# Splitting the end-node fetch of the message phase between indirect gathers and single-row loads, with a separate staging area and a Vector loop unrolled by eight

A Trainium2 kernel in raw Bass, reviewed for correctness before it was run.

## The reference

~~~python
import numpy as np
import jax
import jax.numpy as jnp
def _softmax(x, axis=-1):
    return jax.nn.softmax(x, axis=axis)
def _gelu(x):
    return jax.nn.gelu(x, approximate=True)
def _silu(x):
    return jax.nn.silu(x)
def _sigmoid(x):
    return jax.nn.sigmoid(x)
def _layernorm(x, axis=-1, eps=1e-05):
    m = jnp.mean(x, axis=axis, keepdims=True)
    v = jnp.var(x, axis=axis, keepdims=True)
    return (x - m) / jnp.sqrt(v + eps)
def _scatter_add(tgt, idx, src, axis=0):
    return tgt.at[idx].add(src)
def _segment_sum(src, seg, n):
    return jax.ops.segment_sum(src, seg, n)
kernel_name = 'mk_gnn_preln_d1_gnn_r32_8821ce'
def setup_inputs(seed: int=0):
    np.random.seed(seed)
    _w = jnp.asarray
    def _rec_inputs():
        import jax
        import jax.numpy as jnp
        _gk = jax.random.key(seed)
        x = -0.000202 + 1 * jax.random.normal(jax.random.fold_in(_gk, 1), (50000, 128), jnp.float32)
        src = jax.random.randint(jax.random.fold_in(_gk, 2), (25000,), 0, 50000, jnp.int32)
        dst = jnp.minimum((50000 * jax.random.uniform(jax.random.fold_in(_gk, 3), (25000,)) ** 2.0).astype(jnp.int32), 49999)
        _o = jnp.argsort(dst, stable=True)
        src = src[_o]
        dst = dst[_o]
        edge_attr_32 = 0.000196303 + 1.00016 * jax.random.normal(jax.random.fold_in(_gk, 11), (25000, 32), jnp.float32)
        return (x, src, dst, edge_attr_32)
    x, src, dst, edge_attr_32 = _rec_inputs()
    def _L0_gnn_setup():
        import jax, jax.numpy as jnp
        import numpy as np
        N = 50000
        E = 25000
        NODE_DIM = 128
        EDGE_DIM = 32
        HIDDEN = 128
        def _linear_params(key, fan_in, fan_out):
            kw, kb = jax.random.split(key)
            bound = 1.0 / np.sqrt(fan_in)
            W = jax.random.uniform(kw, (fan_in, fan_out), minval=-bound, maxval=bound, dtype=jnp.float32)
            b = jax.random.uniform(kb, (fan_out,), minval=-bound, maxval=bound, dtype=jnp.float32)
            return (W, b)
        key = jax.random.key(seed)
        ks = jax.random.split(key, 7)
        h = jax.random.normal(ks[0], (N, NODE_DIM), dtype=jnp.float32)
        edge_index = jax.random.randint(ks[1], (2, E), 0, N, dtype=jnp.int64)
        edge_attr = jax.random.normal(ks[2], (E, EDGE_DIM), dtype=jnp.float32)
        Wm1, bm1 = _linear_params(ks[3], 2 * NODE_DIM + EDGE_DIM, HIDDEN)
        Wm2, bm2 = _linear_params(ks[4], HIDDEN, HIDDEN)
        Wu1, bu1 = _linear_params(ks[5], NODE_DIM + HIDDEN, HIDDEN)
        Wu2, bu2 = _linear_params(ks[6], HIDDEN, NODE_DIM)
        return {'h': h, 'edge_attr': edge_attr, 'Wm1': Wm1, 'bm1': bm1, 'Wm2': Wm2, 'bm2': bm2, 'Wu1': Wu1, 'bu1': bu1, 'Wu2': Wu2, 'bu2': bu2, 'edge_index': edge_index}
    _L0_gnn_all = _L0_gnn_setup()
    _L0_gnn_in = {k: v for k, v in _L0_gnn_all.items() if k in ('Wm1', 'bm1', 'Wm2', 'bm2', 'Wu1', 'bu1', 'Wu2', 'bu2')}
    del _L0_gnn_all
    return {'x': x, 'src': src, 'dst': dst, 'edge_attr_32': edge_attr_32, 'L0_gnn_Wm1': _L0_gnn_in['Wm1'], 'L0_gnn_bm1': _L0_gnn_in['bm1'], 'L0_gnn_Wm2': _L0_gnn_in['Wm2'], 'L0_gnn_bm2': _L0_gnn_in['bm2'], 'L0_gnn_Wu1': _L0_gnn_in['Wu1'], 'L0_gnn_bu1': _L0_gnn_in['bu1'], 'L0_gnn_Wu2': _L0_gnn_in['Wu2'], 'L0_gnn_bu2': _L0_gnn_in['bu2']}
def reference(x, src, dst, edge_attr_32, L0_gnn_Wm1, L0_gnn_bm1, L0_gnn_Wm2, L0_gnn_bm2, L0_gnn_Wu1, L0_gnn_bu1, L0_gnn_Wu2, L0_gnn_bu2):
    import jax
    import jax.numpy as jnp
    def _L0_gnn_ref(h, edge_attr, Wm1, bm1, Wm2, bm2, Wu1, bu1, Wu2, bu2, edge_index):
        import jax, jax.numpy as jnp
        import numpy as np
        N = 50000
        E = 25000
        NODE_DIM = 128
        EDGE_DIM = 32
        HIDDEN = 128
        def _linear_params(key, fan_in, fan_out):
            kw, kb = jax.random.split(key)
            bound = 1.0 / np.sqrt(fan_in)
            W = jax.random.uniform(kw, (fan_in, fan_out), minval=-bound, maxval=bound, dtype=jnp.float32)
            b = jax.random.uniform(kb, (fan_out,), minval=-bound, maxval=bound, dtype=jnp.float32)
            return (W, b)
        src = edge_index[0]
        dst = edge_index[1]
        msg_input = jnp.concatenate([h[src], h[dst], edge_attr], axis=-1)
        x = jax.nn.relu(msg_input @ Wm1 + bm1)
        messages = jax.nn.relu(x @ Wm2 + bm2)
        agg = jax.ops.segment_sum(messages, dst, num_segments=N)
        update_input = jnp.concatenate([h, agg], axis=-1)
        u = jax.nn.relu(update_input @ Wu1 + bu1)
        h_new = h + (u @ Wu2 + bu2)
        return h_new
    edge_index = jnp.stack([src, dst])
    h = jnp.maximum(_layernorm(x, axis=-1), 0.0)
    x = x + _L0_gnn_ref(h, edge_attr_32, L0_gnn_Wm1, L0_gnn_bm1, L0_gnn_Wm2, L0_gnn_bm2, L0_gnn_Wu1, L0_gnn_bu1, L0_gnn_Wu2, L0_gnn_bu2, edge_index)
    return x
_drawn_inputs = setup_inputs
def setup_inputs(seed=0):
    import zlib
    import numpy as np
    out = dict(_drawn_inputs(seed))
    spreads = {}
    factors = {'edge_attr_32': 8.0,
     'L0_gnn_Wm1': 6.792,
     'L0_gnn_bm1': 25.389,
     'L0_gnn_Wm2': 4.96,
     'L0_gnn_bm2': 33.164,
     'L0_gnn_bu1': 6.228,
     'L0_gnn_bu2': 4.107}
    for name, (base, spread) in spreads.items():
        noise = np.random.default_rng([zlib.crc32(name.encode()), seed]).standard_normal(out[name].shape)
        drawn = base * np.exp(spread * noise) if base else spread * noise
        out[name] = jnp.asarray(drawn.astype(out[name].dtype))
    for name, factor in factors.items():
        out[name] = (out[name] * factor).astype(out[name].dtype)
    return out
~~~

## The kernel before

This version passed the check below.

Parts that the change does not touch are left out, as marked.

~~~python
from contextlib import ExitStack
import numpy as np
import concourse.bass as bass
from concourse import mybir
F32 = mybir.dt.float32
F32R = mybir.dt.float32r
I32 = mybir.dt.int32
ALU = mybir.AluOpType
ACT = mybir.ActivationFunctionType
AX_X = mybir.AxisListType.X
P = 128
N, E, D, DE = 50000, 25000, 128, 32
W = 4 * P
STEPS = -(-E // W)
ET = 4 * STEPS
SPARE = 3
GROUPS = -(-N // W)
LAST = N - W
NEW = (GROUPS - 1) * W
EPS = 1e-5
STAT = 10
TABLE = 18
AHEAD = 3
assert GROUPS == 2 * STEPS and (NEW - LAST) % 4 == 0
def run_steps(eng, total, first, last, unroll, body):
    first, last = -(-first // unroll) * unroll, last // unroll * unroll
    for s in range(first):
        body(s, s % unroll, s // unroll)
    with eng.Fori(first // unroll, last // unroll) as use:
        for slot in range(unroll):
            body(use * unroll + slot, slot, use)
    for s in range(last, total):
        body(s, s % unroll, s // unroll)
def at_least(s, k):
    return not isinstance(s, int) or s >= k
def below(s, k):
    return not isinstance(s, int) or s < k
def build(nc, x, ends, dst_rows, dst_cols, edge_t, wm1, bm1, wm2, bm2, wu1, bu1, wu2, bu2, out):
    with ExitStack() as ctx:
        def sb(name, shape, dt=F32, on=ctx):
            return on.enter_context(nc.sbuf_tensor(name, shape, dt))
        def ps(name, shape, dt=F32):
            return ctx.enter_context(nc.psum_tensor(name, shape, dt))
        def sem(name):
            return ctx.enter_context(nc.semaphore(name))
        hu_d = nc.dram_tensor("hu_scratch", (GROUPS, P, W), F32).ap()
        xh_d = nc.dram_tensor("xh_scratch", (GROUPS, P, W), F32).ap()
        ext_d = nc.dram_tensor("extremes_scratch", (2, ET), F32).ap()
        rng_d = nc.dram_tensor("ranges_scratch", (GROUPS, 2), I32).ap()
        w_src, w_dst, w_msg = sb("w_src", [P, D]), sb("w_dst", [P, D]), sb("w_msg", [P, D])
# ... lines 51 to 57 left out
        place, ones = sb("place", [P, 4]), sb("ones", [P, 1])
        ranges = sb("ranges", [1, GROUPS * 2], I32)
        msgs = sb("msgs", [P, ET + SPARE, D])
        hu_i, xh_i = sb("hu_i", [P, 4, W]), sb("xh_i", [P, 4, W])
        ht = sb("ht", [P, 2, 4, W])
        xh_o = sb("xh_o", [P, 2, 2, W])
        banks = [ps(f"bank{i}", [P, W]) for i in range(8)]
        s_w = sem("weights_loaded")
        s_idx = sem("indices_loaded")
        s_cst = sem("constants_made")
        s_pre = sem("table_steps")
        s_ext = sem("extremes_moved")
        s_rng = sem("ranges_moved")
        s_xn = [sem(f"nodes_loaded{i}") for i in range(4)]
        s_ed = [sem(f"edges_loaded{i}") for i in range(4)]
        s_xg = [sem(f"ends_gathered{i}") for i in range(4)]
        s_last = [sem(f"last_ends_gathered{t}") for t in range(8)]
        s_made = sem("gathers_issued")
        s_stat = sem("stat")
        s_sd = sem("sd_ready")
        s_zv = sem("z_by_vector")
        s_za = sem("z_by_scalar")
        s_xs, s_xh = sem("x_and_h_summed"), sem("xh_ready")
        s_tre, s_trn = sem("ends_transposed"), sem("nodes_transposed")
        s_hte, s_htn = sem("ht_of_ends_ready"), sem("ht_of_nodes_ready")
        s_hus, s_hu = sem("wh_summed"), sem("wh_ready")
        s_m1, s_m2, s_msg = sem("m1_summed"), sem("m2_summed"), sem("msg_summed")
        s_m1t, s_m2t, s_msgs = sem("m1t_ready"), sem("m2t_ready"), sem("msgs_ready")
        s_sto = [sem(f"scratch_stored{i}") for i in range(2)]
        s_ldh = [sem(f"hu_loaded{i}") for i in range(4)]
# ... lines 88 to 100 left out
        def load_hu(sp, g, slot):
            sp.dma_start(hu_i[:, slot, :], hu_d[g]).then_inc(s_ldh[slot], 16)
        def load_xh(sp, g, slot):
            sp.dma_start(xh_i[:, slot, :], xh_d[g]).then_inc(s_ldx[slot], 16)
        class EdgeTiles:
            def __init__(self, eng, name):
                self.eng = eng
                self.regs = [eng.alloc_register(f"{name}_range{i}") for i in range(8)]
                self.count = eng.alloc_register(f"{name}_count")
                self.in_pair = [eng.alloc_register(f"{name}_in_pair{i}") for i in range(2)]
            def begin(self):
                self.eng.reg_mov(self.count, 0)
# ... lines 113 to 119 left out
            def wait_for_slot(self, pair):
                count = self.in_pair[pair]
                self.eng.wait_ge(s_used[pair], self.eng.snap(count, min_val=1, max_val=GROUPS * ET))
                self.eng.reg_add(count, count, 1)
            def visit(self, g, slot, regular, more, before=None):
                eng = self.eng
                if slot == 0 and at_least(g, 1):
# ... lines 127 to 133 left out
                with eng.If(hi > lo + 2):
                    more(lo + 2, 8 + slot, None)
                    with eng.If(hi > lo + 3):
                        with eng.Fori(lo + 3, hi, 4) as k:
                            more(k, 12, 0)
                            more(k + 1, 13, 0)
                            with eng.If(hi > k + 2):
                                more(k + 2, 14, 1)
                                more(k + 3, 15, 1)
                regular(lo + 1, 2 * slot + 1, 1)
        with ExitStack() as one:
            xg = sb("xg", [P, 4, 8, D], on=one)
            xn = sb("xn", [P, 4, 8, D], on=one)
            zn = sb("zn", [P, 2, 8, D], on=one)
            edge = sb("edge", [DE, 4, W], on=one)
            ident = sb("ident", [P, P], on=one)
            ends_all = sb("ends_all", [P, STEPS, 8], I32, on=one)
            dst_i = sb("dst_i", [P, ET + SPARE], I32, on=one)
            minus_i = sb("minus_i", [P, GROUPS], I32, on=one)
            rows_i = sb("rows_i", [ET // 2, 2, P], I32, on=one)
            ext = sb("ext", [ET // 2, 2, 2], on=one)
            base_i = sb("base_i", [GROUPS, 1], I32, on=one)
            first, last = sb("first", [GROUPS, 1], on=one), sb("last", [GROUPS, 1], on=one)
            lo_f, hi_f = sb("lo_f", [GROUPS, 1], on=one), sb("hi_f", [GROUPS, 1], on=one)
            rng_i = sb("rng_i", [GROUPS, 2], I32, on=one)
            bn = sb("bn", [P, 2, 16, 6], on=one)
            pair, diff = sb("pair", [P, 16, 2], on=one), sb("diff", [P, 16], on=one)
            sq, var, sd = (sb(n, [P, 16], on=one) for n in ("sq", "var", "sd"))
            r0, r1, r2 = (sb(n, [P, 16], on=one) for n in ("r0", "r1", "r2"))
            eps = sb("eps", [P, 1], on=one)
            rstd, shift = (sb(n, [P, 2, 16], on=one) for n in ("rstd", "shift"))
            m1t, m2t = sb("m1t", [P, W], on=one), sb("m2t", [P, W], on=one)
            spare = zn[:, 0, :, :].rearrange("p t d -> p (t d)")
            ext_all = spare[:, 0:2 * ET].rearrange("p (a k) -> p a k", a=2)
            up_f, down_f = spare[:, 2 * ET:3 * ET], spare[:, 3 * ET:4 * ET]
            spare = zn[:, 1, :, :].rearrange("p t d -> p (t d)")[0:GROUPS]
            reaches, hit = spare[:, 0:ET], spare[:, ET:2 * ET]
            ahead, behind = spare[:, 2 * ET:3 * ET], spare[:, 3 * ET:4 * ET]
            rows_f = xh_o[0:ET // 2, 0, 0, 0:2 * P].rearrange("q (k e) -> q k e", k=2)
            node_i = xh_o[:, 0, 1, :].bitcast(I32)
            up_i, down_i = xh_o[:, 1, 0, 0:ET].bitcast(I32), xh_o[:, 1, 0, ET:2 * ET].bitcast(I32)
            p_tr, (p_m1, p_m2, p_msg, p_hu) = banks[0:4], banks[4:8]
            def load_nodes(eng, s, slot):
                if below(s, STEPS - 1):
                    eng.dma_start(xn[:, slot].rearrange("p (h j) d -> p h (j d)", h=2),
                                  x[bass.ds(s * 2 * W, 2 * W), :].rearrange("(h p j) d -> p h (j d)", h=2, p=P)
                                  ).then_inc(s_xn[slot], 16)
                else:
                    for h, row in enumerate((s * 2 * W, LAST)):
                        eng.dma_start(xn[:, slot, 4 * h:4 * h + 4],
                                      x[row:row + W, :].rearrange("(p j) d -> p j d", p=P)).then_inc(s_xn[slot], 16)
            def load_edges(eng, s, slot):
                eng.dma_start(edge[:, slot], edge_t[:, bass.ds(s * W, W)]).then_inc(s_ed[slot], 16)
            def store_hu(eng, s, half):
                eng.wait_ge(s_htn, 2 * (s + 1))
                eng.wait_ge(s_hu, 2 * (s + 1))
                eng.dma_start(hu_d[bass.ds(2 * s, 2)].rearrange("g p f -> p g f"), ht[:, half, 2:4]
                              ).then_inc(s_sto[half], 16)
            def store_xh(eng, s, half):
                eng.wait_ge(s_xh, 2 * (s + 1))
                eng.dma_start(xh_d[bass.ds(2 * s, 2)].rearrange("g p f -> p g f"), xh_o[:, half]
                              ).then_inc(s_sto[half], 16)
            def sync_1(sp):
                sp.dma_start(ends_all[:], ends).then_inc(s_idx, 16)
                sp.dma_start(rows_i[:], dst_rows).then_inc(s_ext, 16)
                load_nodes(sp, 0, 0)
                sp.dma_start(dst_i[:], dst_cols).then_inc(s_ext, 16)
                sp.dma_start(b_m1[:], bm1).then_inc(s_w, 16)
                sp.dma_start(b_m2[:], bm2).then_inc(s_w, 16)
                sp.dma_start(b_u1[:], bu1).then_inc(s_w, 16)
                sp.wait_ge(s_pre, 3)
                for a in range(2):
                    sp.dma_start(ext_d[a].rearrange("(q k) -> q k", k=2), ext[:, a, :]).then_inc(s_ext, 16)
                load_nodes(sp, 1, 1)
                load_edges(sp, 0, 0)
                sp.wait_ge(s_ext, 64)
                for a in range(2):
                    sp.dma_start(ext_all[:, a, :], ext_d[a].partition_broadcast(P)).then_inc(s_ext, 16)
                for to, of in ((w_src, wm1[0:D]), (w_dst, wm1[D:2 * D]), (w_edge, wm1[2 * D:2 * D + DE]), (w_msg, wm2),
                               (w_ua, wu1[D:2 * D])):
                    sp.dma_start(to[:], of).then_inc(s_w, 16)
                load_edges(sp, 1, 1)
                load_nodes(sp, 2, 2)
                load_edges(sp, 2, 2)
                load_nodes(sp, 3, 3)
                load_edges(sp, 3, 3)
                for to, of in ((w_uh, wu1[0:D]), (w_out, wu2), (b_out, bu2)):
                    sp.dma_start(to[:], of).then_inc(s_w, 16)
                sp.wait_ge(s_pre, TABLE)
                sp.dma_start(rng_d, rng_i[:]).then_inc(s_rng, 16)
                sp.wait_ge(s_rng, 16)
                sp.dma_start(ranges[:], rng_d.rearrange("(o g) c -> o (g c)", o=1)).then_inc(s_rng, 16)
                for half in range(2):
                    sp.wait_ge(s_sto[half], 32)
                for t in range(8):
                    sp.wait_ge(s_last[t], 16)
                for g in range(4):
                    load_hu(sp, g, g)
                    load_xh(sp, g, g)
                store_hu(sp, STEPS - 1, (STEPS - 1) % 2)
                store_xh(sp, STEPS - 1, (STEPS - 1) % 2)
            def gpsimd_1(pool, tiles):
                pool.iota(base_i[:], [[0, 1]], base=0, channel_multiplier=W).then_inc(s_cst, 1)
                pool.iota(up_i, [[1, ET]], base=1, channel_multiplier=0).then_inc(s_cst, 1)
                pool.iota(down_i, [[-1, ET]], base=ET, channel_multiplier=0).then_inc(s_cst, 1)
                pool.iota(node_i, [[1, 4], [4, P]], base=0, channel_multiplier=0).then_inc(s_cst, 1)
                pool.iota(minus_i[:], [[-W, GROUPS]], base=0, channel_multiplier=0).then_inc(s_cst, 1)
                pool.memset(ident[:], 0.0).then_inc(s_cst, 1)
                pool.memset(msgs[:, ET:, :], 0.0).then_inc(s_cst, 1)
                pool.memset(eps[:], EPS).then_inc(s_cst, 1)
                pool.wait_ge(s_idx, 16)
                for s in range(STEPS):
                    slot, use = s % 4, s // 4
                    if s >= 4:
                        pool.wait_ge(s_tre, 2 * (s - 3))
                    for t in range(8):
                        n = 8 * s + t
                        if n >= AHEAD:
                            pool.wait_ge(s_made, n - AHEAD + 1)
                        pool.indirect_dma_start(
                            xg[:, slot, t, :], None, x,
                            bass.IndirectOffsetOnAxis(ap=ends_all[:, s, t:t + 1], axis=0), engine_sem=s_made
                            ).then_inc(s_xg[slot] if s < STEPS - 1 else s_last[t], 16)
                    if s == 0:
                        pool.wait_ge(s_cst, 6)
                        pool.affine_select(out=ident[:], in_=ident[:], compare_op=ALU.not_equal, fill=1.0, base=0,
                                           pattern=[[-1, P]], channel_multiplier=1).then_inc(s_cst, 1)
            def start_table(dve, did):
                dve.wait_ge(s_ext, 32)
                did(dve.tensor_copy(rows_f, rows_i[:]))
                did(dve.tensor_reduce(ext[:, 0, :], rows_f, AX_X, ALU.min), False)
                did(dve.tensor_reduce(ext[:, 1, :], rows_f, AX_X, ALU.max), False)
                did(dve.tensor_copy(dst_f[:], dst_i[:]), False)
                dve.wait_ge(s_cst, 5)
                did(dve.tensor_copy(node[:], node_i), False)
# ... lines 269 to 271 left out
                did(dve.memset(minus_base[:, GROUPS - 1:GROUPS], -float(LAST)), False)
                did(dve.tensor_scalar(first[:], base_i[:], float(LAST), None, ALU.min), False)
                did(dve.tensor_scalar(last[:], base_i[:], float(LAST), float(W - 1), ALU.min, ALU.add))
            def finish_table(dve, did):
                dve.wait_ge(s_ext, 96)
                did(dve.tensor_scalar(reaches, ext_all[0:GROUPS, 1, :], first[:], None, ALU.is_ge))
                did(dve.scalar_tensor_tensor(out=hit, in0=ext_all[0:GROUPS, 0, :], scalar=last[:],
                                             in1=reaches, op0=ALU.is_le, op1=ALU.mult))
# ... lines 280 to 282 left out
                did(dve.tensor_reduce(lo_f[:], behind, AX_X, ALU.max))
                did(dve.tensor_scalar(r0[0:GROUPS, 0:1], lo_f[:], 2.0, None, ALU.max))
                dve.tensor_scalar(rng_i[:, 0:1], r0[0:GROUPS, 0:1], -1.0, float(ET), ALU.mult, ALU.add)
                did(dve.tensor_scalar(r1[0:GROUPS, 0:1], r0[0:GROUPS, 0:1], -1.0, float(ET + 2), ALU.mult, ALU.add))
                did(dve.tensor_tensor(rng_i[:, 1:2], r1[0:GROUPS, 0:1], hi_f[:], ALU.max))
            def vector_1(dve, tiles):
                steps = [0]
                def did(ins, wait=True):
                    steps[0] += 1
                    ins.then_inc(s_pre, 1)
                    if wait:
                        dve.wait_ge(s_pre, steps[0])
                start_table(dve, did)
                def stat_of_nodes(s, slot, t):
                    return dve.bn_stats(bn[:, slot % 2, 8 + t, :], xn[:, slot, t, :])
                def stat_of_ends(s, slot, use):
                    if below(s, STEPS - 1):
                        dve.wait_ge(s_xg[slot], 128 * use + 128)
                    for t in range(8):
                        if not below(s, STEPS - 1):
                            dve.wait_ge(s_last[t], 16)
                        ins = dve.bn_stats(bn[:, (slot + 1) % 2, t, :], xg[:, slot, t, :])
                    ins.then_inc(s_stat, 1)
                def statistics(s, slot, between):
                    half = slot % 2
                    of = slice(0 if at_least(s, 1) else 8, 16 if below(s, STEPS) else 8)
                    if at_least(s, 2):
                        dve.wait_ge(s_za, 2 * (s - 1))
                        dve.wait_ge(s_zv, 2 * (s - 2))
                    dve.wait_ge(s_stat, STAT * s + 1)
                    dve.tensor_tensor(pair[:, of], bn[:, half, of, 1:3], bn[:, half, of, 4:6], ALU.add).then_inc(s_stat, 1)
                    dve.tensor_tensor(diff[:, of], bn[:, half, of, 1], bn[:, half, of, 4], ALU.subtract
                                      ).then_inc(s_stat, 1)
                    between(0)
                    dve.wait_ge(s_stat, STAT * s + 3)
                    dve.scalar_tensor_tensor(out=sq[:, of], in0=diff[:, of], scalar=0.25, in1=diff[:, of], op0=ALU.mult,
                                             op1=ALU.mult).then_inc(s_stat, 1)
                    between(1)
                    dve.wait_ge(s_stat, STAT * s + 4)
                    dve.scalar_tensor_tensor(out=var[:, of], in0=pair[:, of, 1], scalar=1.0 / D, in1=sq[:, of], op0=ALU.mult,
                                             op1=ALU.add).then_inc(s_stat, 1)
                    for i in range(2, 6):
                        between(i)
                    dve.wait_ge(s_sd, s + 1)
                    dve.reciprocal(r0[:, of], sd[:, of]).then_inc(s_stat, 1)
                    between(6)
                    dve.wait_ge(s_stat, STAT * s + 6)
                    dve.scalar_tensor_tensor(out=r1[:, of], in0=r0[:, of], scalar=-0.5, in1=r0[:, of], op0=ALU.mult,
                                             op1=ALU.mult).then_inc(s_stat, 1)
                    between(7)
                    dve.wait_ge(s_stat, STAT * s + 7)
                    dve.scalar_tensor_tensor(out=r2[:, of], in0=var[:, of], scalar=EPS, in1=r1[:, of], op0=ALU.add,
                                             op1=ALU.mult).then_inc(s_stat, 1)
                    between(8)
                    dve.wait_ge(s_stat, STAT * s + 8)
                    dve.scalar_tensor_tensor(out=rstd[:, half, of], in0=r2[:, of], scalar=1.5, in1=r0[:, of], op0=ALU.add,
                                             op1=ALU.mult).then_inc(s_stat, 1)
                    between(9)
                    dve.wait_ge(s_stat, STAT * s + 9)
                    dve.scalar_tensor_tensor(out=shift[:, half, of], in0=pair[:, of, 0], scalar=-0.5, in1=rstd[:, half, of],
                                             op0=ALU.mult, op1=ALU.mult).then_inc(s_stat, 1)
                    between(10)
                    between(11)
                def x_plus_h(s, slot, h):
                    half = slot % 2
                    dve.tensor_tensor(xh_o[:, half, h, :].rearrange("p (j d) -> p j d", j=4),
                                      zn[:, half, 4 * h:4 * h + 4, :], xn[:, slot, 4 * h:4 * h + 4, :], ALU.add
                                      ).then_inc(s_xs, 1)
                def add_b_out(s, slot, h):
                    dve.wait_ge(s_xs, 2 * s + h + 1)
                    dve.tensor_tensor(xh_o[:, slot % 2, h, :], xh_o[:, slot % 2, h, :], b_out[:], ALU.add
                                      ).then_inc(s_xh, 1)
                def normalise(s, slot):
                    dve.wait_ge(s_stat, STAT * (s + 2))
                    half = (slot + 1) % 2
                    for t in range(8):
                        ins = dve.tensor_scalar(xg[:, slot, t, :], xg[:, slot, t, :], rstd[:, half, t:t + 1],
                                                shift[:, half, t:t + 1], ALU.mult, ALU.add)
                        if t % 4 == 3:
                            ins.then_inc(s_zv, 1)
                def body(s, slot, use):
                    prev, after = (slot - 1) % 4, (slot + 1) % 4
                    if not at_least(s, 1):
                        dve.wait_ge(s_xn[0], 16)
                        for t in range(8):
                            ins = stat_of_nodes(0, 0, t)
                        ins.then_inc(s_stat, 1)
                        finish_table(dve, did)
                        assert steps[0] == TABLE
                    if below(s, STEPS - 1):
                        dve.wait_ge(s_xn[after], 16 * (use + (slot == 3)) + (16 if below(s, STEPS - 2) else 32))
                    def between(i):
                        if i < 8 and below(s, STEPS - 1):
                            stat_of_nodes(s + 1, after, i)
                        if i == 8 and at_least(s, 1):
                            dve.wait_ge(s_za, 2 * s)
                            if at_least(s, 3):
                                dve.wait_ge(s_sto[prev % 2], 64 * use + 32 * ((slot - 1) // 2))
                        if i in (8, 9) and at_least(s, 1):
                            x_plus_h(s - 1, prev, i - 8)
                        if i >= 10 and at_least(s, 1):
                            if not at_least(s, 2):
                                dve.wait_ge(s_w, 16 * 11)
                            add_b_out(s - 1, prev, i - 10)
                    def nothing(i):
                        pass
                    statistics(s, slot, between if below(s, STEPS - 1) else nothing)
                    if at_least(s, 1):
                        normalise(s - 1, prev)
                    if not below(s, STEPS - 1):
                        for i in range(8, 12):
                            between(i)
                    if not at_least(s, 4) and at_least(s, 3):
                        tiles.begin()
                    if below(s, STEPS):
                        stat_of_ends(s, slot, use)
                run_steps(dve, STEPS + 1, 4, STEPS - 2, 4, body)
            def scalar_1(act, tiles):
                act.wait_ge(s_w, 16 * 11)
                act.wait_ge(s_cst, 8)
                def root(s):
                    of = slice(0 if at_least(s, 1) else 8, 16 if below(s, STEPS) else 8)
                    act.wait_ge(s_stat, STAT * s + 5)
                    act.activation(sd[:, of], var[:, of], ACT.Sqrt, bias=eps[:]).then_inc(s_sd, 1)
                def normalise(s, slot, tiles_of):
                    act.wait_ge(s_stat, STAT * s + 10)
                    for t in tiles_of:
                        ins = act.activation(zn[:, slot % 2, t - 8, :], xn[:, slot, t - 8, :], ACT.Relu,
                                             bias=shift[:, slot % 2, t:t + 1], scale=rstd[:, slot % 2, t:t + 1])
                    ins.then_inc(s_za, 1)
                def relu_ends(s, slot):
                    for q in range(2):
# ... lines 415 to 431 left out
                def msgs_of(s):
                    act.wait_ge(s_msg, s + 1)
                    act.activation(msgs[:, bass.ds(4 * s, 4), :], p_msg[:].rearrange("p (j d) -> p j d", j=4),
                                   ACT.Copy).then_inc(s_msgs, 1)
                def body(s, slot, use):
                    prev = (slot - 1) % 4
                    if at_least(s, 2) and below(s, STEPS - 2):
                        act.wait_ge(s_xs, 2 * (s - 1))
                        load_nodes(act, s + 2, (slot + 2) % 4)
# ... lines 441 to 490 left out
            def tensor_1(pe, tiles):
                pe.wait_ge(s_w, 16 * 11)
                pe.wait_ge(s_cst, 9)
                def transposes_of_ends(s, slot):
                    for q in range(2):
                        pe.wait_ge(s_zv, 2 * s + q + 1)
                        if at_least(s, 1):
                            pe.wait_ge(s_hte, 2 * (s - 1) + q + 1)
                        for j in range(4):
                            ins = pe.transpose(p_tr[q][:, j * P:(j + 1) * P], xg[:, slot, 4 * q + j, :], ident[:])
                        ins.then_inc(s_tre, 1)
                def transposes_of_nodes(s, slot):
                    for q in range(2):
# ... lines 504 to 506 left out
                        for j in range(4):
                            ins = pe.transpose(p_tr[2 + q][:, j * P:(j + 1) * P], zn[:, slot % 2, 4 * q + j, :], ident[:])
                        ins.then_inc(s_trn, 1)
                def w_h(s, slot, n):
                    pe.wait_ge(s_htn, 2 * s + 1 + n)
# ... lines 512 to 527 left out
                def msg_of(s):
# ... lines 529 to 531 left out
                    for j in range(4):
                        ins = pe.matmul(p_msg[:, j * D:(j + 1) * D], m2t[:, j * P:(j + 1) * P], w_ua[:],
                                        start=True, stop=True)
                    ins.then_inc(s_msg, 1)
                def body(s, slot, use):
                    prev, prev2 = (slot - 1) % 4, (slot - 2) % 4
                    if at_least(s, 2):
# ... lines 539 to 576 left out
        with ExitStack() as two:
# ... lines 578 to 583 left out
            def sync_2(sp):
                for half in range(2):
                    sp.wait_ge(s_sto[half], 32 * ((STEPS + 1 - half) // 2))
                def store(g, slot):
                    sp.wait_ge(s_fin, g + 1)
                    if below(g, GROUPS - 1):
                        rows, of = out[bass.ds(g * W, W), :], out_o[:, slot, :]
                    else:
                        rows, of = out[NEW:N, :], out_o[(NEW - LAST) // 4:P, slot, :]
                    sp.dma_start(rows.rearrange("(p j) d -> p (j d)", j=4), of).then_inc(s_out[slot], 16)
                def body(g, slot, use):
                    if at_least(g, 3) and below(g, GROUPS - 1):
                        sp.wait_ge(s_ut, g - 2)
# ... lines 597 to 603 left out
                for slot in range(4):
                    sp.wait_ge(s_out[slot], 16 * len(range(slot, GROUPS, 4)))
            def gpsimd_2(pool, tiles):
                pool.wait_ge(s_pre, TABLE)
                tiles.begin()
                def body(g, slot, use):
                    def part(k, at):
                        return pool.tensor_tensor(low[:, at, :], msgs[:, k, :], high[:, at, :].bitcast(F32), ALU.subtract)
                    def regular(k, at, n):
                        pool.wait_ge(s_hi, 2 * g + n + 1)
                        part(k, at).then_inc(s_lo, 1)
                    def more(k, at, pair):
                        pool.wait_ge(s_hi_x, tiles.up_to())
                        part(k, at).then_inc(s_lo_x, 1)
                    def place_of(k):
                        if slot < 3:
                            if at_least(g, 4):
                                pool.wait_ge(s_dist, 3 * use + slot - 2)
                            pool.tensor_tensor(place[:, slot:slot + 1], dst_f[:, bass.ds(k, 1)],
                                               minus_base[:, bass.ds(g, 1)], ALU.add).then_inc(s_rel, 1)
                    if not at_least(g, 1):
                        pool.memset(ones[:], 1.0).then_inc(s_one, 1)
                    tiles.visit(g, slot, regular, more, place_of)
                run_steps(pool, GROUPS, 4, GROUPS, 4, body)
            def vector_2(dve, tiles):
# ... lines 629 to 646 left out
                def add_w_h(g, slot, use):
                    dve.wait_ge(s_agg, g + 1)
                    dve.wait_ge(s_ldh[slot], 16 * use + 16)
                    dve.tensor_tensor(hu_i[:, slot, :], p_agg[slot][:], hu_i[:, slot, :], ALU.add).then_inc(s_pre_u, 1)
                def finish(g, slot, use):
                    dve.wait_ge(s_o, g + 1)
# ... lines 653 to 655 left out
                    elif not at_least(g, 1):
                        for half in range(2):
                            dve.wait_ge(s_sto[half], 32 * ((STEPS + 1 - half) // 2))
                    dve.tensor_tensor(out_o[:, slot, :], p_out[slot][:], xh_i[:, slot, :], ALU.add).then_inc(s_fin, 1)
                def body(g, slot, use):
                    if below(g, GROUPS):
                        onehots(g, slot)
# ... lines 663 to 667 left out
            def scalar_2(act, tiles):
# ... lines 669 to 697 left out
                def u_of(g, slot):
                    act.wait_ge(s_pre_u, g + 1)
                    if at_least(g, 2):
                        act.wait_ge(s_o, g - 1)
                    act.activation(u_t[:, slot % 2, :], hu_i[:, slot, :], ACT.Relu).then_inc(s_ut, 1)
                def body(g, slot, use):
                    if below(g, GROUPS):
                        high_parts(g, slot, use)
# ... lines 706 to 708 left out
            def tensor_2(pe, tiles):
                def sums(g, slot, use):
# ... lines 711 to 715 left out
                    def regular(k, at, n):
# ... lines 717 to 724 left out
                        if n == 1:
                            ins.then_inc(s_agg, 1)
                    def more(k, at, pair):
                        count = tiles.up_to()
# ... lines 729 to 731 left out
                        if pair is not None:
                            ins.then_inc(s_used[pair], 1)
                    if at_least(g, 4):
                        pe.wait_ge(s_pre_u, g - 3)
                    tiles.visit(g, slot, regular, more)
                def outs(g, slot):
# ... lines 738 to 741 left out
                    for j in range(4):
                        ins = pe.matmul(to[:, j * D:(j + 1) * D], u_t[:, slot % 2, j * P:(j + 1) * P],
                                        w_out[:], start=True, stop=True)
                    ins.then_inc(s_o, 1)
                def body(g, slot, use):
                    if at_least(g, 3):
                        outs(g - 3, (slot - 3) % 4)
                    if below(g, GROUPS):
                        sums(g, slot, use)
                run_steps(pe, GROUPS + 3, 8, GROUPS, 4, body)
            def sync(sp):
                sync_1(sp)
                sync_2(sp)
            def gpsimd(pool):
                tiles = EdgeTiles(pool, "pool")
                gpsimd_1(pool, tiles)
                gpsimd_2(pool, tiles)
            def vector(dve):
                tiles = EdgeTiles(dve, "dve")
# ... lines 761 to 766 left out
            def tensor(pe):
                tiles = EdgeTiles(pe, "pe")
                tensor_1(pe, tiles)
                tensor_2(pe, tiles)
            with nc.Block() as block:
                block.sync(sync)
                block.gpsimd(gpsimd)
                block.vector(vector)
                block.scalar(scalar)
                block.tensor(tensor)
def kernel(**inputs):
    import concourse.bacc as bacc
    from concourse.bass_utils import run_bass_kernel_spmd
    src, dst = np.asarray(inputs["src"]), np.asarray(inputs["dst"])
    pad = ET * P - E
    both = np.stack([np.pad(a, (0, pad)).reshape(STEPS, 4, P) for a in (src, dst)], 1)
    ends = both.reshape(STEPS, 8, P).transpose(2, 0, 1)
    dst_rows = np.pad(dst, (0, pad), mode="edge").reshape(ET // 2, 2, P)
    dst_cols = np.pad(dst, (0, pad + SPARE * P), constant_values=-1).reshape(ET + SPARE, P).T
    edge_t = np.pad(np.asarray(inputs["edge_attr_32"]), ((0, pad), (0, 0))).T
    def get(name):
        return np.asarray(inputs["L0_gnn_" + name])
    arrays = {
        "x": np.asarray(inputs["x"]), "ends": ends, "dst_rows": dst_rows, "dst_cols": dst_cols, "edge_t": edge_t,
        "wm1": get("Wm1"), "bm1": get("bm1").reshape(D, 1), "wm2": get("Wm2"), "bm2": get("bm2").reshape(D, 1),
        "wu1": get("Wu1"), "bu1": get("bu1").reshape(D, 1), "wu2": get("Wu2"),
        "bu2": np.broadcast_to(get("bu2"), (P, 4, D)).reshape(P, W),
    }
    arrays = {k + "_in": np.ascontiguousarray(v) for k, v in arrays.items()}
    nc = bacc.Bacc("TRN2", target_bir_lowering=False, num_devices=1)
    args = [nc.dram_tensor(k, v.shape, mybir.dt.from_np(v.dtype), kind="ExternalInput").ap() for k, v in arrays.items()]
    out = nc.dram_tensor("out", (N, D), F32, kind="ExternalOutput").ap()
    build(nc, *args, out)
    return run_bass_kernel_spmd(nc, [arrays], core_ids=[0]).results[0]["out"]
~~~

## The change

The Pool queue's indirect gathers bound the first phase, so some of that work moves to the otherwise idle Sync queue. In every eighth step (7, 15, …, 47) the eighth tile of end nodes is fetched as 128 single-row DMAs, whose row numbers Sync loads into registers. The eighth tile of every slot-3 step lands in `far`, a staging area in `xh_i` that is not needed until phase two. Fetches into it therefore need not wait for a ring slot, and Vector normalises from `far` into `xg`.

~~~diff
--- before.py
+++ after.py
@@ -20,8 +20,9 @@
 EPS = 1e-5
 STAT = 10
 TABLE = 18
 AHEAD = 3
+BY_ROW = range(7, STEPS - 1, 8)
 assert GROUPS == 2 * STEPS and (NEW - LAST) % 4 == 0
 def run_steps(eng, total, first, last, unroll, body):
     first, last = -(-first // unroll) * unroll, last // unroll * unroll
     for s in range(first):
@@ -34,9 +35,9 @@
 def at_least(s, k):
     return not isinstance(s, int) or s >= k
 def below(s, k):
     return not isinstance(s, int) or s < k
-def build(nc, x, ends, dst_rows, dst_cols, edge_t, wm1, bm1, wm2, bm2, wu1, bu1, wu2, bu2, out):
+def build(nc, x, ends, row_ends, dst_rows, dst_cols, edge_t, wm1, bm1, wm2, bm2, wu1, bu1, wu2, bu2, out):
     with ExitStack() as ctx:
         def sb(name, shape, dt=F32, on=ctx):
             return on.enter_context(nc.sbuf_tensor(name, shape, dt))
         def ps(name, shape, dt=F32):
@@ -71,8 +72,9 @@
         s_xn = [sem(f"nodes_loaded{i}") for i in range(4)]
         s_ed = [sem(f"edges_loaded{i}") for i in range(4)]
         s_xg = [sem(f"ends_gathered{i}") for i in range(4)]
         s_last = [sem(f"last_ends_gathered{t}") for t in range(8)]
+        s_far, s_row = sem("far_tiles_gathered"), sem("rows_fetched")
         s_made = sem("gathers_issued")
         s_stat = sem("stat")
         s_sd = sem("sd_ready")
         s_zv = sem("z_by_vector")
@@ -172,8 +174,10 @@
             rows_f = xh_o[0:ET // 2, 0, 0, 0:2 * P].rearrange("q (k e) -> q k e", k=2)
             node_i = xh_o[:, 0, 1, :].bitcast(I32)
             up_i, down_i = xh_o[:, 1, 0, 0:ET].bitcast(I32), xh_o[:, 1, 0, ET:2 * ET].bitcast(I32)
             p_tr, (p_m1, p_m2, p_msg, p_hu) = banks[0:4], banks[4:8]
+            far = xh_i[:, 1:4, :].rearrange("p a (b d) -> p (a b) d", d=D)
+            row_i = hu_i[0:1, 0:2, :].rearrange("o a w -> o (a w)")[:, 0:P * len(BY_ROW)].bitcast(I32)
             def load_nodes(eng, s, slot):
                 if below(s, STEPS - 1):
                     eng.dma_start(xn[:, slot].rearrange("p (h j) d -> p h (j d)", h=2),
                                   x[bass.ds(s * 2 * W, 2 * W), :].rearrange("(h p j) d -> p h (j d)", h=2, p=P)
@@ -194,8 +198,9 @@
                 eng.dma_start(xh_d[bass.ds(2 * s, 2)].rearrange("g p f -> p g f"), xh_o[:, half]
                               ).then_inc(s_sto[half], 16)
             def sync_1(sp):
                 sp.dma_start(ends_all[:], ends).then_inc(s_idx, 16)
+                sp.dma_start(row_i, row_ends).then_inc(s_idx, 16)
                 sp.dma_start(rows_i[:], dst_rows).then_inc(s_ext, 16)
                 load_nodes(sp, 0, 0)
                 sp.dma_start(dst_i[:], dst_cols).then_inc(s_ext, 16)
                 sp.dma_start(b_m1[:], bm1).then_inc(s_w, 16)
@@ -222,14 +227,25 @@
                 sp.wait_ge(s_pre, TABLE)
                 sp.dma_start(rng_d, rng_i[:]).then_inc(s_rng, 16)
                 sp.wait_ge(s_rng, 16)
                 sp.dma_start(ranges[:], rng_d.rearrange("(o g) c -> o (g c)", o=1)).then_inc(s_rng, 16)
+                sp.wait_ge(s_idx, 32)
+                row_regs = [sp.alloc_register(f"row{i}") for i in range(16)]
+                with sp.Fori(0, len(BY_ROW)) as n:
+                    for p in range(0, P, 16):
+                        sp.load(row_regs, row_i[0:1, bass.ds(n * P + p, 16)])
+                        for i, reg in enumerate(row_regs):
+                            sp.dma_start(far[p + i:p + i + 1, bass.ds(2 * n + 1, 1), :].rearrange("o k d -> o (k d)"),
+                                         x[bass.ds(sp.snap(reg, min_val=0, max_val=N - 1), 1), :]).then_inc(s_row, 16)
+                    sp.wait_ge(s_row, n * (16 * P) + 16 * P)
                 for half in range(2):
                     sp.wait_ge(s_sto[half], 32)
                 for t in range(8):
                     sp.wait_ge(s_last[t], 16)
                 for g in range(4):
                     load_hu(sp, g, g)
+                    if g == 0:
+                        sp.wait_ge(s_zv, 2 * (STEPS - 1))
                     load_xh(sp, g, g)
                 store_hu(sp, STEPS - 1, (STEPS - 1) % 2)
                 store_xh(sp, STEPS - 1, (STEPS - 1) % 2)
             def gpsimd_1(pool, tiles):
@@ -240,21 +256,26 @@
                 pool.iota(minus_i[:], [[-W, GROUPS]], base=0, channel_multiplier=0).then_inc(s_cst, 1)
                 pool.memset(ident[:], 0.0).then_inc(s_cst, 1)
                 pool.memset(msgs[:, ET:, :], 0.0).then_inc(s_cst, 1)
                 pool.memset(eps[:], EPS).then_inc(s_cst, 1)
-                pool.wait_ge(s_idx, 16)
+                pool.wait_ge(s_idx, 32)
+                n = 0
                 for s in range(STEPS):
                     slot, use = s % 4, s // 4
                     if s >= 4:
                         pool.wait_ge(s_tre, 2 * (s - 3))
                     for t in range(8):
-                        n = 8 * s + t
+                        if t == 7 and s in BY_ROW:
+                            continue
+                        to, landed = xg[:, slot, t, :], s_xg[slot] if s < STEPS - 1 else s_last[t]
+                        if t == 7 and slot == 3:
+                            to, landed = far[:, use, :], s_far
                         if n >= AHEAD:
                             pool.wait_ge(s_made, n - AHEAD + 1)
                         pool.indirect_dma_start(
-                            xg[:, slot, t, :], None, x,
-                            bass.IndirectOffsetOnAxis(ap=ends_all[:, s, t:t + 1], axis=0), engine_sem=s_made
-                            ).then_inc(s_xg[slot] if s < STEPS - 1 else s_last[t], 16)
+                            to, None, x, bass.IndirectOffsetOnAxis(ap=ends_all[:, s, t:t + 1], axis=0),
+                            engine_sem=s_made).then_inc(landed, 16)
+                        n += 1
                     if s == 0:
                         pool.wait_ge(s_cst, 6)
                         pool.affine_select(out=ident[:], in_=ident[:], compare_op=ALU.not_equal, fill=1.0, base=0,
                                            pattern=[[-1, P]], channel_multiplier=1).then_inc(s_cst, 1)
@@ -294,15 +315,22 @@
                         dve.wait_ge(s_pre, steps[0])
                 start_table(dve, did)
                 def stat_of_nodes(s, slot, t):
                     return dve.bn_stats(bn[:, slot % 2, 8 + t, :], xn[:, slot, t, :])
-                def stat_of_ends(s, slot, use):
+                def stat_of_ends(s, slot, use, eighth, turn):
                     if below(s, STEPS - 1):
-                        dve.wait_ge(s_xg[slot], 128 * use + 128)
+                        dve.wait_ge(s_xg[slot], (112 if slot == 3 else 128) * (use + 1))
                     for t in range(8):
+                        of = xg[:, slot, t, :]
                         if not below(s, STEPS - 1):
                             dve.wait_ge(s_last[t], 16)
-                        ins = dve.bn_stats(bn[:, (slot + 1) % 2, t, :], xg[:, slot, t, :])
+                        elif slot == 3 and t == 7:
+                            if eighth == 3:
+                                dve.wait_ge(s_far, 16 * turn + 16)
+                            else:
+                                dve.wait_ge(s_row, (16 * P) * turn + 16 * P)
+                            of = far[:, use, :]
+                        ins = dve.bn_stats(bn[:, (slot + 1) % 2, t, :], of)
                     ins.then_inc(s_stat, 1)
                 def statistics(s, slot, between):
                     half = slot % 2
                     of = slice(0 if at_least(s, 1) else 8, 16 if below(s, STEPS) else 8)
@@ -351,17 +379,19 @@
                 def add_b_out(s, slot, h):
                     dve.wait_ge(s_xs, 2 * s + h + 1)
                     dve.tensor_tensor(xh_o[:, slot % 2, h, :], xh_o[:, slot % 2, h, :], b_out[:], ALU.add
                                       ).then_inc(s_xh, 1)
-                def normalise(s, slot):
+                def normalise(s, slot, use):
                     dve.wait_ge(s_stat, STAT * (s + 2))
                     half = (slot + 1) % 2
                     for t in range(8):
-                        ins = dve.tensor_scalar(xg[:, slot, t, :], xg[:, slot, t, :], rstd[:, half, t:t + 1],
+                        of = far[:, use, :] if slot == 3 and t == 7 else xg[:, slot, t, :]
+                        ins = dve.tensor_scalar(xg[:, slot, t, :], of, rstd[:, half, t:t + 1],
                                                 shift[:, half, t:t + 1], ALU.mult, ALU.add)
                         if t % 4 == 3:
                             ins.then_inc(s_zv, 1)
-                def body(s, slot, use):
+                def body(s, eighth, turn):
+                    slot, use = eighth % 4, 2 * turn + eighth // 4
                     prev, after = (slot - 1) % 4, (slot + 1) % 4
                     if not at_least(s, 1):
                         dve.wait_ge(s_xn[0], 16)
                         for t in range(8):
@@ -387,17 +417,17 @@
                     def nothing(i):
                         pass
                     statistics(s, slot, between if below(s, STEPS - 1) else nothing)
                     if at_least(s, 1):
-                        normalise(s - 1, prev)
+                        normalise(s - 1, prev, use - (slot == 0))
                     if not below(s, STEPS - 1):
                         for i in range(8, 12):
                             between(i)
                     if not at_least(s, 4) and at_least(s, 3):
                         tiles.begin()
                     if below(s, STEPS):
-                        stat_of_ends(s, slot, use)
-                run_steps(dve, STEPS + 1, 4, STEPS - 2, 4, body)
+                        stat_of_ends(s, slot, use, eighth, turn)
+                run_steps(dve, STEPS + 1, 8, STEPS - 2, 8, body)
             def scalar_1(act, tiles):
                 act.wait_ge(s_w, 16 * 11)
                 act.wait_ge(s_cst, 8)
                 def root(s):
@@ -780,15 +810,16 @@
     src, dst = np.asarray(inputs["src"]), np.asarray(inputs["dst"])
     pad = ET * P - E
     both = np.stack([np.pad(a, (0, pad)).reshape(STEPS, 4, P) for a in (src, dst)], 1)
     ends = both.reshape(STEPS, 8, P).transpose(2, 0, 1)
+    row_ends = ends[:, list(BY_ROW), 7].T.reshape(1, -1)
     dst_rows = np.pad(dst, (0, pad), mode="edge").reshape(ET // 2, 2, P)
     dst_cols = np.pad(dst, (0, pad + SPARE * P), constant_values=-1).reshape(ET + SPARE, P).T
     edge_t = np.pad(np.asarray(inputs["edge_attr_32"]), ((0, pad), (0, 0))).T
     def get(name):
         return np.asarray(inputs["L0_gnn_" + name])
     arrays = {
-        "x": np.asarray(inputs["x"]), "ends": ends, "dst_rows": dst_rows, "dst_cols": dst_cols, "edge_t": edge_t,
+        "x": np.asarray(inputs["x"]), "ends": ends, "row_ends": row_ends, "dst_rows": dst_rows, "dst_cols": dst_cols, "edge_t": edge_t,
         "wm1": get("Wm1"), "bm1": get("bm1").reshape(D, 1), "wm2": get("Wm2"), "bm2": get("bm2").reshape(D, 1),
         "wu1": get("Wu1"), "bu1": get("bu1").reshape(D, 1), "wu2": get("Wu2"),
         "bu2": np.broadcast_to(get("bu2"), (P, 4, D)).reshape(P, W),
     }
~~~

## The check

The check is the build for the chip, then a run in the instruction-level simulator with its race detector on. The run must end, and the outputs must be finite and agree with the reference within bounds. The ways it can end:

A. it passes
B. a data race: two accesses to the same memory (SBUF, PSUM or DRAM) that nothing orders, a PSUM bank conflict among them
C. a semaphore race: a wait that different increments can meet, or an increment or clear that is not ordered with a wait and can change what the wait sees
D. deadlock or hang: instructions wait on each other for ever, whether the build finds the cycle, the simulator stops, or the run times out
E. NaN or inf turns up in an output or on the way
F. wrong values: finite, but they differ from the reference by more than the check allows
G. a read of memory that was never written or still holds another tile's data, or an access out of bounds
H. the build refuses the kernel: no space, an operand or instruction that the hardware rules do not allow, or a check of the builder such as low-precision accumulation
I. the chip stops the program with an error

## The review, before the run

Constants: STEPS = 49, GROUPS = 98, and `BY_ROW` is 7, 15, 23, 31, 39, 47, so six steps.

**Staging area `far`.** `xh_i[:, 1:4, :]` gives 3·4 = 12 tiles of 128 columns. Slot-3 steps are 3, 7, …, 47, with `use` 0 to 11. Pool writes the even tiles (steps 3, 11, …, 43). Sync writes tile `2 * n + 1` for step 8n+7, whose `use` is 2n+1. Every tile is written exactly once, on all 128 partitions (8 blocks of 16). There is no reuse inside phase one and no unwritten byte.

**Handing `xh_i` back.** `load_xh` for slots 1 to 3 follows `sp.wait_ge(s_zv, 2 * (STEPS - 1))`, which is 96. `normalise` adds 2 per step, so 96 means step 47 is done. The instruction that reads tile 11 (t = 7) carries that last increment. Earlier reads precede it on Vector. Vector waited for Pool's writes and Sync waited for its own. Closed.

**Handing `hu_i` back.** `row_i` is 768 words in slots 0 and 1 of partition 0. Sync reads it with `sp.load` after `s_idx` reaches 32, and `load_hu` overwrites it later on the same engine. This relies on a register load being finished before later Sync instructions. The dependent row DMAs and the `s_row` wait lie between the two.

**`xg[:, 3, 7]`.** No gather writes it now; Vector's `normalise` does. Transposes of step s−4 must have read it first. Vector has waited on `s_xg[3]` for the seven gathers of step s, which Pool issued only after `s_tre` ≥ 2(s−3). That covers both halves of step s−4, so the order is transitive.

**Counts.**
- `s_xg[3]` receives 7·16 = 112 per use, matching `112 * (use + 1)`. Other slots receive 128. Step 48 still uses `s_last`.
- `s_far` receives 16 at steps 3, 11, …, 43. The wait is `16 * turn + 16` with eighth = 3. The gather of step 11 waits for `s_tre` ≥ 16, after Vector's first `s_far` wait, so two never overlap.
- `s_row` receives 128·16 = 2048 per trip. Sync waits for the full count before the next trip, so Vector's `2048 * turn + 2048` cannot be met by later rows. The total is 12288. The Trainium skill's DMA page warns about a semaphore shared by DMAs in flight; waiting for the whole batch answers that.
- `s_idx` now has two DMAs, and both waiters ask for 32.
- `s_made` uses a running `n` that counts only issued gathers, so skipped tiles do not stall Pool.

**Vector loop.** `run_steps(dve, 50, 8, 47, 8)` gives static steps 0–7, a loop over turns 1–4 (8–39), and static 40–49. `2 * turn + eighth // 4` equals s // 4 in every case. The `s_xn` and `s_sto` formulas therefore keep their values. `use - (slot == 0)` gives the previous step's use: eighth 0 gives 2·turn−1 and eighth 4 gives 2·turn. `tiles.begin()` still runs once, at s = 3.

**Deadlock.** Sync enters the row loop after `TABLE` and the range load, neither of which needs step 7. Act issues the later node loads, and Sync stores only step 48, so a Sync busy with rows blocks nobody. Step 47's rows need only Sync, and the `s_zv` wait needs nothing Sync issues afterwards.

**Indices and layout.** `row_ends` is `ends[:, BY_ROW, 7].T`, so word 128n+p is partition p of step 8n+7, which matches `far[p + i]`. Values are int32 within 0..N−1, padding is 0, and the argument order matches `build`. The arithmetic is unchanged.

**Least trust.** The Sync loop: sixteen registers in one `sp.load`, 128 `snap`s per trip, and DMAs with register offsets on both the DRAM and SBUF sides. No shown line uses a DMA with a moving SBUF address, although the skill's DMA page lists an SBUF base in the address table. A builder limit here would be a refusal. The second doubt is how the race detector treats the register load against `load_hu`.

A 79%, B 6%, C 3%, D 2%, E 1%, F 1%, G 2%, H 5%, I 1%.

Forecast: A

## The result

The version passed the check.

## An earlier try

An earlier version of this change failed with a semaphore race:

~~~text
SemaphoreRace: SP (I-116) increments semaphore 127:rows_fetched from 2048 to 2064 and is not ordered after DVE (I-5200)'s wait for it >= 2048, which can be met by SP (I-116) (incremented it to 16), SP (I-129) (incremented it to 32), SP (I-142) (incremented it to 48), SP (I-155) (incremented it to 64), SP (I-168) (incremented it to 80), SP (I-181) (incremented it to 96), SP (I-194) (incremented it to 112), SP (I-207) (incremented it to 128), SP (I-220) (incremented it to 144), SP (I-233) (incremented it to 160), SP (I-246) (incremented it to 176), SP (I-259) (incremented it to 192), SP (I-272) (incremented it to 208), SP (I-285) (incremented it to 224), SP (I-298) (incremented it to 240), SP (I-311) (incremented it to 256), SP (I-331) (incremented it to 272), SP (I-344) (incremented it to 288), SP (I-357) (incremented it to 304), SP (I-370) (incremented it to 320), SP (I-383) (incremented it to 336), SP (I-396) (incremented it to 352), SP (I-409) (incremented it to 368), SP (I-422) (incremented it to 384), SP (I-435) (incremented it to 400), SP (I-448) (incremented it to 416), SP (I-461) (incremented it to 432), SP (I-474) (incremented it to 448), SP (I-487) (incremented it to 464), SP (I-500) (incremented it to 480), SP (I-513) (incremented it to 496), SP (I-526) (incremented it  [cut]
~~~

From that version to this one:

~~~diff
--- before.py
+++ after.py
@@ -230,18 +230,19 @@
                 sp.dma_start(ranges[:], rng_d.rearrange("(o g) c -> o (g c)", o=1)).then_inc(s_rng, 16)
                 sp.wait_ge(s_idx, 32)
                 row_regs = [sp.alloc_register(f"row{i}") for i in range(16)]
                 with sp.Fori(0, len(BY_ROW)) as n:
                     for p in range(0, P, 16):
                         sp.load(row_regs, row_i[0:1, bass.ds(n * P + p, 16)])
                         for i, reg in enumerate(row_regs):
                             sp.dma_start(far[p + i:p + i + 1, bass.ds(2 * n + 1, 1), :].rearrange("o k d -> o (k d)"),
                                          x[bass.ds(sp.snap(reg, min_val=0, max_val=N - 1), 1), :]).then_inc(s_row, 16)
+                    sp.wait_ge(s_row, n * (16 * P) + 16 * P)
                 for half in range(2):
                     sp.wait_ge(s_sto[half], 32)
                 for t in range(8):
                     sp.wait_ge(s_last[t], 16)
                 for g in range(4):
                     load_hu(sp, g, g)
                     if g == 0:
                         sp.wait_ge(s_zv, 2 * (STEPS - 1))
                     load_xh(sp, g, g)
~~~

## Why

The rows semaphore decides this version, and the earlier try shows it.

**`s_row`.** A trip of Sync's loop issues 8 · 16 = 128 row DMAs of 16 each, so it adds 2048. Vector waits with `dve.wait_ge(s_row, (16 * P) * turn + 16 * P)`: 2048 for turn 0, 12288 for turn 5. Without a wait at the end of the trip, Sync could start the second trip while rows of the first were still in flight. A row of the second trip could then stand in for a missing row of the first in Vector's count.

The failed run reports this: SP I-116 increments the semaphore "from 2048 to 2064" and is not ordered after a DVE wait for 2048. Since 128 · 16 = 2048, that is the first row of the second trip. The same instruction also appears as the increment to 16, the first row of the first trip.

The only change between the two versions is `sp.wait_ge(s_row, n * (16 * P) + 16 * P)`. With it, every increment counted in a trip's total has arrived before the next trip issues anything. Sync does not wait for Vector to have seen the count. The pass shows that the producer's own wait for the full batch is enough for the detector.

**`s_xg[3]`.** Steps of slot 3 now put seven gathers on this semaphore, and Vector asks for `(112 if slot == 3 else 128) * (use + 1)`. Had 128 stayed, Vector would stop at step 3 in `stat_of_ends` with only 112 there. The next increments are Pool's gathers of step 7, behind `pool.wait_ge(s_tre, 2 * (s - 3))`, that is 8. That needs the transposes of step 3, which wait for `normalise(3)`, later in Vector's code than its stopped wait. Pool and Tensor would wait for Vector, and Vector for Pool (not run).

**`s_far`.** Steps 3, 11, …, 43 each add 16. Pool issues step 11 only after `s_tre` reaches 16, so after the transposes of step 7. Those follow `normalise(7)` on Vector, which comes after Vector's first `s_far` wait. Two such gathers are never in flight together.

**`far` given back.** `sp.wait_ge(s_zv, 2 * (STEPS - 1))` asks for 96, the count after `normalise(47)`, the last reader of `far`. It stands before every `load_xh`. The `s_last` waits alone would not cover this: they follow gathers that wait for `s_tre` ≥ 90, which reaches only step 44. Without the `s_zv` wait, `load_xh(sp, 3, 3)` could overwrite tile 11 while Vector reads it (not run).

**`xg[:, 3, 7]`.** `normalise` now writes this tile from `far` with no gather into it. Vector has already waited for the other seven gathers of the same step, and Pool issued those after the transposes of four steps before. The old contents have been read.

**The unrolling.** `run_steps(dve, STEPS + 1, 8, STEPS - 2, 8, body)` gives static steps 0 to 7, loop turns 1 to 4 and static 40 to 49. `2 * turn + eighth // 4` equals s // 4 throughout, so the older `use` formulas keep their values. `use - (slot == 0)` names the use of the previous step: at s = 48 it is 12 − 1 = 11.

**Not settled.** Only the `s_row` wait was tested by a version without it. The pass shows that `sp.load` from `row_i`, followed by `load_hu` over the same words, is accepted here. It does not show which rule makes it so. No time is shown, so a gain over the earlier kernel is unproven.

## On a chip

The simulator pass does not show the speed: Sync waits for each batch of 128 rows to land, and the Trainium skill's DMA page gives a DMA a fixed cost of about 2 µs, mostly completion latency. That page also says a semaphore counts the finishes of separate DMA engines, so the full-batch wait matters on the chip too. Between the register loads from `row_i` and the later `load_hu` stand the row DMAs that use the loaded registers and the `s_row` wait for them; no page or run shown states how silicon orders a register load against a later DMA.

## The review in hindsight

The review was right. The step that decided it is "Sync waits for the full count before the next trip, so Vector's `2048 * turn + 2048` cannot be met by later rows." The earlier try, which lacked just that wait, failed with just that race, so the argument named a line on which the result hung.

The working for `s_far` (step 11 behind `s_tre` ≥ 16) and for `s_zv` (96 means step 47 is done) holds on recount.

The least trust went to the register loads and the moving SBUF address in Sync's loop. The run shows that the builder and the simulator accept both, and the review kept that doubt small. A recount found no flaw in its reasoning.

## What to carry to other kernels

When a loop issues many DMAs on one semaphore and another engine waits for a running total, check that no DMA of the next batch can be issued before the whole current batch has landed. A wait by the issuing engine for the full count at the end of each trip was enough here; the version without it was a semaphore race. When some transfers move to another queue or buffer, recount every total that included them and find the last reader of any borrowed buffer before it is filled again.
